# Two cross-attention stages and two mixture-of-experts layers over 1024 tokens

A Trainium2 kernel in raw Bass, and a series of changes to it. Each change is traced through the code, then its result is given.

The kernel gives each engine its own instruction stream and orders the streams only by counting semaphores. The first attention runs over four combos of batch and head half: the PE writes rough scores into `flat`, the DVE takes row maxima, the PE then issues ten blocks of exact scores per combo into banks 3 and 4, the ACT exponentiates them into three rotating `pT` slots, and the PE accumulates the outputs in bank 5. The rough scores and maxima of the next combo are interleaved with the blocks of the current one. An eight-expert layer then gathers tokens by one-hot `pick` matrices, scales each expert's output by scores from `gather_scores` and `slot_scores`, and scatters the results back through banks 6 and 7. A masked attention and a 32-expert layer follow, the latter in a hardware loop over three weight slots.

## The inputs

The reference program's inputs, by name, type and shape:

~~~text
x: float32 [2, 512, 128]
ctx_1024: float32 [2, 154, 128]
mask_BxSxS2_bk0: bool [2, 512, 154]
L0_xattn_Wq: float32 [128, 128]
L0_xattn_bq: float32 [128]
L0_xattn_Wk: float32 [128, 128]
L0_xattn_bk: float32 [128]
L0_xattn_Wv: float32 [128, 128]
L0_xattn_bv: float32 [128]
L0_xattn_Wo: float32 [128, 128]
L0_xattn_bo: float32 [128]
L0_ffn_gate_w: float32 [8, 128]
L0_ffn_ln_w: float32 [128]
L0_ffn_ln_b: float32 [128]
L0_ffn_fc1s: float32 [8, 512, 128]
L0_ffn_b1s: float32 [8, 512]
L0_ffn_fc2s: float32 [8, 128, 512]
L0_ffn_b2s: float32 [8, 128]
L1_xattn_W_attn: float32 [128, 256]
L1_ffn_Wr: float32 [128, 32]
L1_ffn_br: float32 [32]
L1_ffn_Wg_s: float32 [128, 64]
L1_ffn_bg_s: float32 [64]
L1_ffn_Wu_s: float32 [128, 64]
L1_ffn_bu_s: float32 [64]
L1_ffn_Wd_s: float32 [64, 128]
L1_ffn_bd_s: float32 [128]
L1_ffn_Wg: float32 [32, 128, 64]
L1_ffn_bg: float32 [32, 64]
L1_ffn_Wu: float32 [32, 128, 64]
L1_ffn_bu: float32 [32, 64]
L1_ffn_Wd: float32 [32, 64, 128]
L1_ffn_bd: float32 [32, 128]
~~~

## The kernel

This version passes the check below. Parts that the changes do not touch are left out, as marked.

~~~python
from contextlib import ExitStack
import numpy as np
import concourse.bass as bass
from concourse import mybir
P = 128
D = 128
B, S = 2, 512
T = B * S // P
TB = T // B
SK = 154
HEADS, DH = 16, 8
HH = HEADS // 2
FLAT = HH * SK
NBLK = -(-FLAT // P)
HW = HH * DH
COMBOS = 2 * B
E0, F0 = 8, 512
FT = F0 // P
CAP = B * S // E0
E1, I1, TOP = 32, 64, 8
PAIRS = E1 // 2 + 1
LOOPS = PAIRS // 3
GW = 3 * P + P
REC = GW + 2
EPS = 1e-5
ROUGH_AT = (1, 3, 5, 7)
SECOND_PICKS = {0: (0, 2), 1: (2, 5), 2: (5, T)}
VGROUPS = ((0, 4), (4, 8), (8, NBLK))
SHIFTS = [28, 24, 20, 16, 12, 8, 4, 0]
MASKED = -3.0e38
NOSLOT = 200.0
F32 = mybir.dt.float32
F32R = mybir.dt.float32r
BF16 = mybir.dt.bfloat16
I32 = mybir.dt.int32
U8 = mybir.dt.uint8
ALU = mybir.AluOpType
ACT = mybir.ActivationFunctionType
AX = mybir.AxisListType
PACK = {}
_at = 0
for _name, _width in (("ident", P), ("headmask", HH), ("vmask", NBLK * HH), ("tri", P), ("group", P),
                      ("iota", P), ("jf", len(SHIFTS)), ("cand0", 1), ("bo", D), ("bq", 2), ("bk", 2), ("bv", 1),
                      ("ln_w", 1), ("ln_b", 1), ("bd_s", 1), ("b1", E0 * FT), ("esel", E0), ("row", 1)):
    PACK[_name] = (_at, _at + _width)
    _at += _width
NPACK = _at
def build(nc, x_d, ctx2_d, mask_d, watt_d, ind_d, pack_d, rows_d, gate_d, fc1_d, fc2_d, wout_d, wr_d, rec_d,
          bd_d, out_d):
    with ExitStack() as ctx:
        def sb(name, shape, dt=F32):
            return ctx.enter_context(nc.sbuf_tensor(name, shape, dt))
        def sem(name):
            return ctx.enter_context(nc.semaphore(name))
# ... lines 55 to 67 left out
        bank = ctx.enter_context(nc.psum_tensor("bank", [P, 8, 512], F32))
# ... lines 69 to 83 left out
        def const(name):
            return pack[:, PACK[name][0]:PACK[name][1]]
# ... lines 86 to 88 left out
        arena_a = sb("arena_a", [P, E0 * T * P], F32R)
        qa, qb, ka, kb = lay(arena_a, ([P, 2, S], [P, 2, S], [P, 2, NBLK * P], [P, 2, NBLK * P]))
        pickT, = lay(arena_a, ([P, E0, T * P],))
        arena_b = sb("arena_b", [P, T * E0 * P], F32R)
# ... lines 93 to 96 left out
        arena_c = sb("arena_c", [P, 8192])
        vraw, vaug, pT = lay(arena_c, ([P, NBLK, D], [P, B, 2, NBLK, P], [P, 3, S]))
        ind = pT[HW:HW + HH, :, :].rearrange("p a b -> p (a b)")[:, 0:NBLK * P]
        ygT, hid, aff, left, wsel, wrow, slotT, sm = lay(arena_c, (
            [P, E0 * P], [P, 2, FT, P], [P, T, E1], [P, T, E1], [P, T, E1],
# ... lines 102 to 111 left out
        rstd = sb("rstd", [P, 2, TB])
        neghalf = sb("neghalf", [P, TB])
        warm = sb("warm", [P, 1])
        onesrow = sb("onesrow", [1, P])
        onesb = sb("onesb", [P, P], BF16)
# ... lines 117 to 161 left out
        def f32(ap):
            return ap.bitcast(F32)
        L = {n: sem("ld_" + n) for n in ("x0", "x1", "ctx2", "watt", "pack", "rows", "gate", "fc1", "fc2", "mask", "wout", "wr", "bd", "ind")}
        names = """var_ready rstd_ready consts_ready xn_ready xnT_psum xnT_ready q_psum qhi_ready qlo_ready k_psum
        kT_ready khi_ready klo_ready ka_first kb_ind expanded v_psum vraw_ready vaug_ready rough_done max_done
        mT_psum mT_ready score_psum exp_done pv_done o_psum osb_ready rsum_done att_ready attT_ready proj_psum xbo_ready
        pad_zero ones_ready sm_filled x1_ready y0_ready y0T_psum y0T_ready logit_psum lgsub_ready lgexp_ready sc_ready screp_ready srep_psum srep_ready
        count_ready ok_ready nok_psum delta_ready prefix_ready cand_ready thr_psum gteq_ready pre_psum slot_ready
        pick_ready yh_ready yhi_ready ylo_ready res_ready gath_psum ygT_ready wrow_psum wrow_ready w_psum w_ready
        esel_ready slotT_psum slotT_ready slotb_psum fc1_psum hid_ready schi_ready sclo_ready
        fc2_psum ohi_ready olo_ready pickT_ready scat_psum scT_ready back_psum x2_ready
        y2_ready y2T_psum y2T_ready s1_psum keep_ready sm_ready negmax_ready p1_ready srec_ready p1T_psum p1T_ready
        cw_psum cw_ready r1_psum r1_ready o1_psum x3_ready y3_ready y3T_psum y3T_ready y3hi_ready y3lo_ready
        lr_psum aff_ready wsel_ready wT_psum whi_ready w3_ready w3ones_ready bdhi_ready bdlo_ready rec_ready0 rec_ready1 rec_ready2 split_ready
        bias_ready rec_asked split_begun gate_psum upw_psum sil_ready gu_ready hh_ready hhi_ready hlo_ready down_done y_psum yT_ready
        warm_done outT_psum out_ready stored dve_chain""".split()
        Z = {n: sem(n) for n in names}
        block = ctx.enter_context(nc.Block())
        def indicators(copy, b, g):
            v = vaug[:, b, g, :, :].rearrange("p i (a h d) -> p i a h d", a=2, h=HH)
            mask_ = const("vmask").rearrange("p (i h) -> p i h", i=NBLK)
            copy(v[:, :, 1 - g], mask_[:, :, :, None].broadcast_to([P, NBLK, HH, DH])).then_inc(Z["ones_ready"], 1)
        @block.sync
        def _(sp):
# ... lines 186 to 212 left out
        def _(pool):
            rstds = [0]
            def rsqrt():
                rstds[0] += 1
                pool.wait_ge(Z["var_ready"], rstds[0])
                h = (rstds[0] - 1) % 2
                pool.tensor_tensor(rstd[:, h], vareps[:, h], neghalf[:, :], ALU.pow).then_inc(Z["rstd_ready"], 1)
            pool.memset(neghalf[:, :], -0.5).then_inc(Z["consts_ready"], 1)
            pool.memset(onesrow[:, :], 1.0).then_inc(Z["consts_ready"], 1)
            pool.memset(onesb[:, :], 1.0).then_inc(Z["consts_ready"], 1)
# ... lines 223 to 229 left out
            def expand(dst, src, c, rows):
                b, g = c // 2, c % 2
                expansions[0] += 1
                if expansions[0] > 1:
                    pool.wait_ge(Z["expanded"], expansions[0] - 1)
                pool.tensor_tensor(dst[0:rows, c % 2, 0:FLAT].rearrange("p (h k) -> p h k", h=HH),
                                   f32(src[0:rows, g, b, None, :]).broadcast_to([rows, HH, SK]),
                                   const("headmask")[0:rows, :, None].broadcast_to([rows, HH, SK]),
                                   ALU.mult).then_inc(Z["expanded"], 1)
            def values(b):
                pool.wait_ge(Z["vraw_ready"], 3 * (b + 1))
                for g in range(2):
                    v = vaug[:, b, g, :, :].rearrange("p i (a h d) -> p i a h d", a=2, h=HH)
                    pool.tensor_tensor(v[:, :, g], vraw[:, :, g * HW:(g + 1) * HW].rearrange("p i (h d) -> p i h d", h=HH),
                                       vm[:, :, :, None].broadcast_to([P, NBLK, HH, DH]), ALU.mult)\
                        .then_inc(Z["vaug_ready"], 1)
            vm = const("vmask").rearrange("p (i h) -> p i h", i=NBLK)
            pool.wait_ge(Z["klo_ready"], 1)
            expand(kb, klo, 0, HW)
            expand(ka, khi, 1, P)
            expand(kb, klo, 1, HW)
            pool.wait_ge(Z["expanded"], 3)
            values(0)
            rsqrt()
            for g in range(2):
                indicators(pool.tensor_copy, 1, g)
            for c in range(2, COMBOS):
                if c == 2:
                    pool.wait_ge(L["x0"], 16)
                    pool.wait_ge(L["x1"], 16)
                    pool.tensor_tensor(x1[:, :, :], x[:, :, :], const("bo")[:, None, :].broadcast_to([P, T, D]),
                                       ALU.add).then_inc(Z["xbo_ready"], 1)
                pool.wait_ge(Z["o_psum"], c - 1)
                expand(ka, khi, c, P)
                expand(kb, klo, c, HW)
                if c == 2:
                    values(1)
            pool.wait_ge(L["mask"], 16)
            rsqrt()
            rsqrt()
            rsqrt()
            rsqrt()
            pool.wait_ge(Z["y0_ready"], 2 * TB)
            pool.tensor_tensor(res[:, :, :], x1[:, :, :], y0[:, :, :], ALU.add).then_inc(Z["res_ready"], 1)
            pool.memset(sm[:, :, :], MASKED).then_inc(Z["sm_filled"], 1)
# ... lines 275 to 293 left out
            def split_lo(u):
                pool.tensor_tensor(wlo[:, u, :], rec[:, u, 0:3 * P], f32(whi[:, u, 0:3 * P]), ALU.subtract)\
                    .then_inc(Z["split_ready"], 1)
# ... lines 297 to 318 left out
        def _(dve):
# ... lines 320 to 342 left out
            def norm(src, dst, t0, done):
                center(measure(src, t0), src, dst, t0, done)
# ... lines 345 to 352 left out
            dve.tensor_tensor(ka[:, 0, 0:FLAT].rearrange("p (h k) -> p h k", h=HH),
                              f32(khi[:, 0, 0, None, :]).broadcast_to([P, HH, SK]),
                              const("headmask")[:, :, None].broadcast_to([P, HH, SK]), ALU.mult)\
                .then_inc(Z["ka_first"], 1)
            def q_lo(c):
                dve.wait_ge(Z["qhi_ready"], 2 * c + 2)
                dve.scalar_tensor_tensor(qa[HW:P, c % 2, :], bank[HW:P, 6, :], const("bq")[HW:P, c % 2:c % 2 + 1],
                                         f32(qa[HW:P, c % 2, :]), ALU.add, ALU.subtract)\
                    .then_inc(Z["qlo_ready"], 1)
            def maxima(c, i):
                n = c * TB + i
                c0 = 3 * 512 * (i % 2) if c == 0 else 0
                dve.wait_ge(Z["rough_done"], n + 1)
                dve.tensor_reduce(smax[:, n, :], flat[:, c0:c0 + FLAT].rearrange("p (h k) -> p h k", h=HH), AX.X, ALU.max)\
                    .then_inc(Z["max_done"], 1)
            def normalise(c, c0=0, c1=S):
                g = c % 2
                own, other = slice(g * HW, (g + 1) * HW), slice((1 - g) * HW, (2 - g) * HW)
                dve.wait_ge(Z["osb_ready"], c + 1)
                if c >= 2:
                    dve.wait_ge(Z["attT_ready"], 1)
                dve.reciprocal(att[own, c0:c1], osb[other, c0:c1]).then_inc(Z["rsum_done"], 1)
                dve.wait_ge(Z["rsum_done"], c + 1 + (c0 > 0))
                dve.tensor_tensor(att[own, c0:c1], osb[own, c0:c1], att[own, c0:c1], ALU.mult)\
                    .then_inc(Z["att_ready"], 1)
            def residual(b, c0=0, c1=S):
                dve.wait_ge(Z["proj_psum"], b + 1 + (c0 > 0))
                dve.wait_ge(Z["xbo_ready"], 1)
                v = x1[:, b * TB:(b + 1) * TB, :].rearrange("p t d -> p (t d)")[:, c0:c1]
                dve.tensor_tensor(v, bank[:, 5 if c0 else 7, c0:c1], v, ALU.add).then_inc(Z["x1_ready"], 1)
            q_lo(0)
            for i in range(TB):
                maxima(0, i)
            dve.tensor_copy(trib[:, :], const("tri")).then_inc(Z["consts_ready"], 1)
            dve.tensor_copy(groupb[:, :], const("group")).then_inc(Z["consts_ready"], 1)
            def logit_bank(b):
                return bank[:, (2, 6)[b], 0:TB * E0].rearrange("p (t e) -> p t e", t=TB)
# ... lines 390 to 393 left out
                dve.tensor_tensor(lg[:, ts], logit_bank(b), small[:, 0, ts, None].broadcast_to([P, TB, E0]), ALU.subtract)\
                    .then_inc(Z["lgsub_ready"], 1)
            def gate_scores(b):
                ts = slice(b * TB, (b + 1) * TB)
                dve.wait_ge(Z["lgexp_ready"], b + 1)
                link(dve.tensor_reduce(small[:, 1, ts], lg[:, ts], AX.X, ALU.add))
                link(dve.reciprocal(small[:, 2, ts], small[:, 1, ts]))
                dve.tensor_tensor(sc[:, ts], lg[:, ts], small[:, 2, ts, None].broadcast_to([P, TB, E0]), ALU.mult)\
                    .then_inc(Z["sc_ready"], 1)
                dve.wait_ge(Z["sc_ready"], b + 1)
                dve.tensor_copy(screp[:, ts], sc[:, ts, :, None].broadcast_to([P, TB, E0, P // E0]))\
                    .then_inc(Z["screp_ready"], 1)
            for c in range(COMBOS):
                if c + 1 < COMBOS:
                    q_lo(c + 1)
                    for i in range(TB):
                        if c and i == 1:
                            normalise(c - 1)
                        maxima(c + 1, i)
                        if c == 0 and i == 1:
                            dve.wait_ge(L["x1"], 16)
                            norm(x, xn, TB, "xn_ready")
                    if c == 2:
                        residual(0)
            normalise(2)
            dve.wait_ge(Z["x1_ready"], 1)
            norm(x1, y0, 0, "y0_ready")
            dve.wait_ge(Z["y0_ready"], TB)
            norm(y0, xn, 0, "yh_ready")
            gate_shift(0)
            dve.wait_ge(L["mask"], 16)
            dve.tensor_scalar(keep[:, :, :], mask[:, :, :], 0.0, None, ALU.is_equal).then_inc(Z["keep_ready"], 1)
            gate_scores(0)
            for c0, c1 in ((0, S // 2), (S // 2, S)):
                normalise(COMBOS - 1, c0, c1)
            for c0, c1 in ((0, S // 2), (S // 2, S)):
                residual(1, c0, c1)
# ... lines 431 to 486 left out
            def picks_turned(e):
                for b in range(B):
                    if b and e >= 2:
                        low_out(e - 2)
                    dve.wait_ge(Z["slotb_psum"], 2 * e + b + 1)
                    dve.tensor_scalar(pickT[:, e, b * S:(b + 1) * S], bank[:, 5, :], const("row"), None, ALU.is_equal)\
                        .then_inc(Z["pickT_ready"], 1)
            def slot_scores(g):
                dve.wait_ge(Z["w_psum"], g + 1)
                n = E0 // 2
                dve.tensor_copy(wslot[:, g * n:(g + 1) * n], bank[:, 1, 0:n]).then_inc(Z["w_ready"], 1)
            def low_out(e):
                dve.wait_ge(Z["ohi_ready"], e + 1)
# ... lines 500 to 555 left out
            for b in range(B):
                cs = slice(b * S, (b + 1) * S)
                dve.wait_ge(Z["y3hi_ready"], b + 1)
                dve.tensor_tensor(y3lo[:, cs], bank[:, b, :], f32(y3hi[:, cs]), ALU.subtract).then_inc(Z["y3lo_ready"], 1)
            def low_weights(b):
                cs = slice(b * S, (b + 1) * S)
                dve.wait_ge(Z["whi_ready"], b + 1)
                dve.tensor_tensor(w3[E1:2 * E1, cs], bank[0:E1, 6 + b, :], f32(w3[0:E1, cs]), ALU.subtract)\
                    .then_inc(Z["w3_ready"], 1)
            for b in range(B):
                ts = slice(b * TB, (b + 1) * TB)
# ... lines 567 to 610 left out
        def _(act):
# ... lines 612 to 619 left out
            def turned(b):
                act.wait_ge(Z["xnT_psum"], b + 1)
                act.copy(xnT[:, b * S:(b + 1) * S], bank[:, 6, :]).then_inc(Z["xnT_ready"], 1)
            def queries(c):
                act.wait_ge(Z["q_psum"], c + 1)
                bq = const("bq")[:, c % 2:c % 2 + 1]
                act.activation(qa[:, c % 2, :], bank[:, 6, :], ACT.Identity, bias=bq).then_inc(Z["qhi_ready"], 1)
                act.activation(qb[0:HW, c % 2, :], bank[0:HW, 6, :], ACT.Identity, bias=bq[0:HW])\
                    .then_inc(Z["qhi_ready"], 1)
            def values(b, r):
                if b and r == 0:
                    act.wait_ge(Z["vaug_ready"], 2 * b)
                i0, i1 = VGROUPS[r]
                act.wait_ge(Z["v_psum"], 3 * b + r + 1)
                act.copy(vraw[:, i0:i1, :].rearrange("p i d -> p (i d)"), bank[:, 6, 0:(i1 - i0) * P])\
                    .then_inc(Z["vraw_ready"], 1)
            def minus_max(c):
                act.wait_ge(Z["mT_psum"], c + 1)
                act.mul(qb[HW:HW + HH, c % 2, :], bank[0:HH, 7, :], -1.0).then_inc(Z["mT_ready"], 1)
# ... lines 639 to 642 left out
            def outputs(c):
                act.wait_ge(Z["o_psum"], c + 1)
                if c:
                    act.wait_ge(Z["att_ready"], c)
                act.copy(osb[:, :], bank[:, 5, :]).then_inc(Z["osb_ready"], 1)
            def gate_input(b):
                act.wait_ge(Z["y0T_psum"], b + 1)
                act.copy(xnT[:, b * S:(b + 1) * S], bank[:, b, :]).then_inc(Z["y0T_ready"], 1)
# ... lines 651 to 654 left out
            def gate_rows(b):
                act.wait_ge(Z["srep_psum"], b + 1)
                act.copy(srep[:, b * S:(b + 1) * S], bank[:, 3 + b, :]).then_inc(Z["srep_ready"], 1)
            turned(0)
            queries(0)
            act.wait_ge(L["ind"], 16)
            act.wait_ge(Z["pad_zero"], 2)
# ... lines 662 to 668 left out
            for c in range(COMBOS):
                for i in range(NBLK):
                    n = c * NBLK + i
                    act.wait_ge(Z["score_psum"], n + 1)
                    if n >= 3:
                        act.wait_ge(*((Z["o_psum"], (n - 2) // NBLK) if (n - 2) % NBLK == 0 else
                                      (Z["pv_done"], n - 2 - (n - 3) // NBLK)))
                    elif n == 0:
                        act.wait_ge(Z["kb_ind"], 2)
                    act.activation(pT[:, n % 3, :], bank[:, 3 + n % 2, :], ACT.Exp, scale=float(DH) ** -0.5)\
                        .then_inc(Z["exp_done"], 1)
                    if c and i == 0:
                        outputs(c - 1)
                    if c + 1 < COMBOS and i == 0:
                        queries(c + 1)
                    if c == 3 and i == 7:
                        gate_input(0)
                    if c == 0 and i == 8:
                        turned(1)
                    if c == 1 and i in (2, 4, 6):
                        values(1, i // 2 - 1)
                    if c == 2 and i == 5:
                        with_bias(0)
                    if c + 1 < COMBOS and i == 8:
                        minus_max(c + 1)
            gate_exp(0)
            outputs(COMBOS - 1)
            gate_rows(0)
            for c0, c1 in ((0, S // 2), (S // 2, S)):
# ... lines 698 to 700 left out
            gate_rows(1)
            act.wait_ge(Z["cw_psum"], 1)
            act.copy(cwa[:, :, :].rearrange("p b d -> p (b d)"), bank[:, 0, 0:B * D])
            act.copy(cwb[:, :, :].rearrange("p b d -> p (b d)"), bank[0:SK - P, 0, B * D:2 * B * D])\
                .then_inc(Z["cw_ready"], 1)
            act.wait_ge(Z["yh_ready"], T)
            act.copy(yhi[:, :, :], xn[:, :, :]).then_inc(Z["yhi_ready"], 1)
            act.wait_ge(Z["sc_ready"], 2)
            act.copy(schl[:, :, 0:E0], sc[:, :, :]).then_inc(Z["schi_ready"], 1)
            act.copy(esel[:, :].rearrange("p (e j) -> p e j", e=E0), ident[0:E0, 0:E0, None].broadcast_to([E0, E0, P]))\
                .then_inc(Z["esel_ready"], 1)
            act.activation(warm[:, :], neghalf[:, 0:1], ACT.Gelu_apprx_tanh).then_inc(Z["warm_done"], 1)
            act.wait_ge(Z["warm_done"], 1)
            for b in range(B):
                act.wait_ge(Z["slotT_psum"], b + 1)
                act.copy(slotT[:, b * S:(b + 1) * S], bank[0:E0, 6 + b, :]).then_inc(Z["slotT_ready"], 1)
            def gathered(g):
                cs = slice(g * S, (g + 1) * S)
                act.wait_ge(Z["gath_psum"], g + 1)
                act.activation(ygT[:, cs], bank[:, 0, :], ACT.Identity, bias=const("ln_b"), scale=const("ln_w"))\
                    .then_inc(Z["ygT_ready"], 1)
            def gathered_scores(g):
                cs = slice(g * S, (g + 1) * S)
                act.wait_ge(Z["wrow_psum"], g + 1)
                act.copy(wrow[:, cs], bank[0:2 * E0, 1, :]).then_inc(Z["wrow_ready"], 1)
            def high_out(e):
                act.wait_ge(Z["fc2_psum"], e + 1)
                act.wait_ge(Z["w_ready"], 1 + 2 * e // E0)
                act.activation(ohi[:, e, :], bank[:, 4, 0:D], ACT.Copy, scale=wslot[:, e:e + 1])\
                    .then_inc(Z["ohi_ready"], 1)
# ... lines 731 to 748 left out
            for b in range(B):
                act.wait_ge(Z["y2T_psum"], b + 1)
                act.copy(xnT[:, b * S:(b + 1) * S], bank[:, 6 + b, :]).then_inc(Z["y2T_ready"], 1)
            for b in range(B):
                act.wait_ge(Z["negmax_ready"], b + 1)
                for t in range(b * TB, (b + 1) * TB):
                    act.activation(sm[:, t, :], sm[:, t, :], ACT.Exp, bias=negmax[:, t:t + 1],
                                   accum_out=ssum[:, t:t + 1]).then_inc(Z["p1_ready"], 1)
            for b in range(B):
                act.wait_ge(Z["p1T_psum"], b + 1)
                act.copy(pTa[:, b, :], bank[:, b, :]).then_inc(Z["p1T_ready"], 1)
                act.copy(pTb[:, b, :], bank[0:SK - P, 3 + 2 * b, :]).then_inc(Z["p1T_ready"], 1)
            act.activation(warm[:, :], neghalf[:, 0:1], ACT.Sigmoid).then_inc(Z["warm_done"], 1)
            for b in range(B):
                act.wait_ge(Z["y3T_psum"], b + 1)
                act.copy(xnT[:, b * S:(b + 1) * S], bank[:, b, :]).then_inc(Z["y3T_ready"], 1)
                act.copy(y3hi[:, b * S:(b + 1) * S], bank[:, b, :]).then_inc(Z["y3hi_ready"], 1)
            for b in range(B):
                act.wait_ge(Z["lr_psum"], b + 1)
                act.activation(aff[:, b * TB:(b + 1) * TB, :].rearrange("p t e -> p (t e)"),
                               bank[:, 3 + 2 * b, 0:TB * E1], ACT.Sigmoid).then_inc(Z["aff_ready"], 1)
            def silu(k, c, u):
                act.wait_ge(Z["gate_psum"], k + 1)
                act.activation(sil[:, c, :], bank[:, c, :], ACT.Silu, bias=bias[:, u, 0:1]).then_inc(Z["sil_ready"], 1)
            def high_hidden(k, c, free=True):
                act.wait_ge(Z["hh_ready"], k + 1)
                if free:
                    act.wait_ge(Z["down_done"], k - 1)
                act.copy(hhi[:, c, :], hh[:, c, :]).then_inc(Z["hhi_ready"], 1)
            def act_step(k, c, u, free=True):
                act.wait_ge(Z["hh_ready"], k - 1)
                silu(k, c, u)
                high_hidden(k - 1, 1 - c, free)
            silu(0, 0, 0)
            for b in range(B):
                act.wait_ge(Z["wT_psum"], b + 1)
                act.copy(w3[0:E1, b * S:(b + 1) * S], bank[0:E1, 6 + b, :]).then_inc(Z["whi_ready"], 1)
            silu(1, 1, 0)
            high_hidden(0, 0, free=False)
            act_step(2, 0, 1, free=False)
            with act.Fori(0, LOOPS) as m:
                for u in range(3):
                    for c in range(2):
                        act_step(m * 6 + (2 * u + 3 + c), 1 - c, (u + 1 + c) % 3)
            act_step(2 * PAIRS - 1, 1, (PAIRS - 1) % 3)
            high_hidden(2 * PAIRS - 1, 1)
            for b in range(B):
                if b == 0:
                    act.wait_ge(Z["down_done"], 2 * PAIRS - 1)
                else:
# ... lines 799 to 802 left out
        def _(pe):
            def turn(dst, src, n=P):
                return pe.transpose(dst, src, ident[0:n, 0:n])
# ... lines 806 to 816 left out
            def turned(b):
# ... lines 818 to 821 left out
                ins.then_inc(Z["xnT_psum"], 1)
            def queries(c):
                b, g = c // 2, c % 2
                take6(Z["qlo_ready"], c + 1)
                pe.wait_ge(Z["xnT_ready"], b + 1)
                pe.matmul(bank[:, 6, :], watt[:, g, :], xnT[:, b * S:(b + 1) * S], start=True, stop=True)\
                    .then_inc(Z["q_psum"], 1)
            def values(b, r):
                take6(Z["vraw_ready"], 3 * b + r + 1)
                i0, i1 = VGROUPS[r]
                for i in range(i0, i1):
                    o = (P * i) % SK
                    ins = pe.matmul(bank[:, 6, (i - i0) * D:(i - i0 + 1) * D], ctx2[:, b, o:o + P], watt[:, 4, :],
                                    start=True, stop=True)
                ins.then_inc(Z["v_psum"], 1)
            chunks = ((0, 512), (512, 1024), (1024, FLAT))
            def rough(c, i):
                n = c * TB + i
                c0 = 0
                if c:
                    pe.wait_ge(Z["max_done"], n)
                else:
                    c0 = 3 * 512 * (i % 2)
                    if i >= 2:
                        pe.wait_ge(Z["max_done"], i - 1)
                if i == 0:
                    pe.wait_ge(Z["qlo_ready"], c + 1)
                    if c:
                        pe.wait_ge(Z["expanded"], 2 * c)
                    else:
                        pe.wait_ge(Z["ka_first"], 1)
                for k0, k1 in chunks:
                    ins = pe.matmul(flat[:, c0 + k0:c0 + k1], qa[:, c % 2, i * P:(i + 1) * P], ka[:, c % 2, k0:k1],
                                    start=True, stop=True)
                ins.then_inc(Z["rough_done"], 1)
            def maxima(c):
                pe.wait_ge(Z["max_done"], TB * (c + 1))
                if c:
                    pe.wait_ge(Z["mT_ready"], c)
                if c == 3:
                    pe.wait_ge(Z["x1_ready"], 1)
                for i in range(TB):
                    ins = turn(bank[0:HH, 7, i * P:(i + 1) * P], smax[:, c * TB + i, :])
                ins.then_inc(Z["mT_psum"], 1)
            def scores(c, i):
                n = c * NBLK + i
                if n >= 2:
                    pe.wait_ge(Z["exp_done"], n - 1)
                if i == 0:
                    pe.wait_ge(Z["qhi_ready"], 2 * c + 2)
                    pe.wait_ge(Z["mT_ready"], c + 1)
                    pe.wait_ge(Z["expanded"], 2 * c + 1)
                    if c == 0:
                        pe.wait_ge(Z["kb_ind"], 2)
                        pe.wait_ge(Z["pad_zero"], 2)
                cols = slice(i * P, (i + 1) * P)
                pe.matmul(bank[:, 3 + n % 2, :], ka[:, c % 2, cols], qa[:, c % 2, :], start=True, stop=False)
                pe.matmul(bank[:, 3 + n % 2, :], kb[0:HW + HH, c % 2, cols], qb[0:HW + HH, c % 2, :],
                          start=False, stop=True).then_inc(Z["score_psum"], 1)
            def attend(c, i):
                b, g, n = c // 2, c % 2, c * NBLK + i
                if i == 0:
                    pe.wait_ge(Z["vaug_ready"], 2 * (b + 1))
                    pe.wait_ge(Z["ones_ready"], 2 * (b + 1))
                    if c:
                        pe.wait_ge(Z["osb_ready"], c)
                pe.wait_ge(Z["exp_done"], n + 1)
                ins = pe.matmul(bank[:, 5, :], vaug[:, b, g, i, :], pT[:, n % 3, :], start=(i == 0),
                                stop=(i == NBLK - 1))
                ins.then_inc(Z["o_psum"] if i == NBLK - 1 else Z["pv_done"], 1)
            def project(b):
                pe.wait_ge(Z["mT_ready"], 3 + b)
                for i in range(TB):
                    half = b and i >= TB // 2
                    pe.wait_ge(Z["attT_ready"], b + 1 + half)
                    ins = pe.matmul(bank[:, 5 if half else 7, i * P:(i + 1) * P], attT[:, i * P:(i + 1) * P],
                                    watt[:, 5, :], start=True, stop=True)
                    if i == TB - 1 or (b and i == TB // 2 - 1):
                        ins.then_inc(Z["proj_psum"], 1)
            def gate_turn(b):
# ... lines 902 to 905 left out
            def logits(b):
                pe.wait_ge(L["gate"], 16)
                pe.wait_ge(Z["y0T_ready"], b + 1)
                for i in range(TB):
                    t = b * TB + i
                    ins = pe.matmul(bank[:, (2, 6)[b], i * E0:(i + 1) * E0], xnT[:, t * P:(t + 1) * P], gate[:, :],
                                    start=True, stop=True)
                ins.then_inc(Z["logit_psum"], 1)
            def score_rows(b):
                pe.wait_ge(Z["screp_ready"], b + 1)
                for i in range(TB):
                    ins = turn(bank[:, 3 + b, i * P:(i + 1) * P], screp[:, b * TB + i].rearrange("p e j -> p (e j)"))
                ins.then_inc(Z["srep_psum"], 1)
            turned(0)
            queries(0)
            rough(0, 0)
            for r in range(3):
                rough(0, r + 1)
                values(0, r)
            maxima(0)
            scores(0, 0)
            for c in range(COMBOS):
                for i in range(NBLK):
                    if c * NBLK + i + 1 < COMBOS * NBLK:
                        scores(c + (i + 1) // NBLK, (i + 1) % NBLK)
                    if c + 1 < COMBOS:
                        if i == 0:
                            queries(c + 1)
                        if i in ROUGH_AT:
                            rough(c + 1, ROUGH_AT.index(i))
                    if c == 0 and i == 8:
                        turned(1)
                    if c == 1 and i in (2, 4, 6):
                        values(1, i // 2 - 1)
                    if c == 2 and i == 7:
                        project(0)
                    if c == 3 and i == 6:
                        gate_turn(0)
                    if c == 3 and i == 8:
                        logits(0)
                    if c + 1 < COMBOS and i == 8:
                        maxima(c + 1)
                    attend(c, i)
            score_rows(0)
            project(1)
            gate_turn(1)
            logits(1)
            score_rows(1)
            pe.wait_ge(L["wout"], 16)
            for b in range(B):
                pe.matmul(bank[:, 0, b * D:(b + 1) * D], ctx2[:, b, 0:P], wout[:, 0, :], start=True, stop=True)
                ins = pe.matmul(bank[0:SK - P, 0, (B + b) * D:(B + b + 1) * D], ctx2[:, b, P:SK], wout[:, 0, :],
                                start=True, stop=True)
            ins.then_inc(Z["cw_psum"], 1)
            pe.wait_ge(Z["consts_ready"], 5)
# ... lines 961 to 972 left out
            for t in range(T - 1):
                n = T - 1 - t
                for k in range(2):
                    pe.matmul(pv[:, k, t + 1:, :], onesb[:, :], gteq[:, k, t, None, :].broadcast_to([P, n, E0]),
                              start=False, stop=(t == T - 2 and k == 1))
            for t in range(T):
                ins = pe.matmul(bank[:, 7, 0:E0], onesb[:, :], gteq[:, 0, t, :], start=(t == 0), stop=(t == T - 1))
# ... lines 980 to 982 left out
            pe.wait_ge(L["rows"], 16)
            pe.wait_ge(Z["slot_ready"], 1)
            for b in range(B):
                for i in range(TB):
                    ins = turn(bank[0:E0, 6 + b, i * P:(i + 1) * P], slot[:, b * TB + i, :])
                ins.then_inc(Z["slotT_psum"], 1)
            pe.wait_ge(Z["ylo_ready"], 1)
            pe.wait_ge(Z["sclo_ready"], 1)
            def gather(g, t0, t1):
                n = E0 // 2
                if g and t0 == 0 and t1:
                    pe.wait_ge(Z["ygT_ready"], g)
                for t in range(t0, t1):
                    pe.wait_ge(Z["pick_ready"], T * g + t + 1)
                    to = pick[:, t, g * n:(g + 1) * n, :].rearrange("p e s -> p (e s)")
                    pe.matmul(bank[:, 0, :], yhi[:, t, :], to, start=(t == 0), stop=False)
                    ins = pe.matmul(bank[:, 0, :], ylo[:, t, :], to, start=False, stop=(t == T - 1))
                    if t == T - 1:
                        ins.then_inc(Z["gath_psum"], 1)
            def gather_scores(g):
                n = E0 // 2
                if g:
                    pe.wait_ge(Z["w_ready"], g)
                for t in range(T):
                    ins = pe.matmul(bank[0:2 * E0, 1, :], schl[:, t, :],
                                    pick[:, t, g * n:(g + 1) * n, :].rearrange("p e s -> p (e s)"),
                                    start=(t == 0), stop=(t == T - 1))
                ins.then_inc(Z["wrow_psum"], 1)
            def slot_scores(g):
                n = E0 // 2
                pe.wait_ge(Z["wrow_ready"], g + 1)
                for j in range(n):
                    e = g * n + j
                    ins = pe.matmul(bank[:, 1, j:j + 1], wrow[:, e * P:(e + 1) * P],
                                    const("esel")[0:2 * E0, e:e + 1], start=True, stop=True)
                ins.then_inc(Z["w_psum"], 1)
            def slots_of(e, b):
                pe.wait_ge(Z["slotT_ready"], b + 1)
                pe.wait_ge(Z["esel_ready"], 1)
                if e or b:
                    pe.wait_ge(Z["pickT_ready"], 2 * e + b)
                pe.matmul(bank[:, 5, :], esel[:, e * P:(e + 1) * P], slotT[:, b * S:(b + 1) * S],
                          start=True, stop=True).then_inc(Z["slotb_psum"], 1)
# ... lines 1026 to 1033 left out
            def second_layer(e):
                pe.wait_ge(Z["hid_ready"], FT * (e + 1))
                if e:
                    pe.wait_ge(Z["olo_ready"], e)
                pe.matmul(bank[:, 4, 0:D], onesrow[:, :], rows[0:1, e * D:(e + 1) * D], start=True, stop=False)
                for f in range(FT):
                    ins = pe.matmul(bank[:, 4, 0:D], hid[:, e % 2, f, :], fc2[:, e, f, :], start=False,
                                    stop=(f == FT - 1))
                ins.then_inc(Z["fc2_psum"], 1)
            def scatter(e):
                pe.wait_ge(Z["olo_ready"], e + 1)
                pe.wait_ge(Z["pickT_ready"], 2 * (e + 1))
                for b in range(B):
                    cs = slice(b * S, (b + 1) * S)
                    pe.matmul(bank[:, 6 + b, :], ohi[:, e, :], pickT[:, e, cs], start=(e == 0), stop=False)
                    ins = pe.matmul(bank[:, 6 + b, :], olo[:, e, :], pickT[:, e, cs], start=False, stop=(e == E0 - 1))
                    if e == E0 - 1:
                        ins.then_inc(Z["scat_psum"], 1)
            gather(0, 0, T)
            for e in range(E0 + 2):
                if e < E0:
                    slots_of(e, 0)
                    first_layer(e)
                    slots_of(e, 1)
                if e >= 2:
                    scatter(e - 2)
                if e == 0:
                    gather_scores(0)
                if e in (1, E0 // 2):
                    slot_scores(2 * e // E0)
                if 1 <= e <= E0:
                    second_layer(e - 1)
                gather(1, *SECOND_PICKS.get(e - 1, (0, 0)))
                if e == E0 // 2 - 1:
                    gather_scores(1)
            for b in range(B):
                pe.wait_ge(Z["scT_ready"], b + 1)
                for i in range(TB):
                    ins = turn(bank[:, b, i * P:(i + 1) * P], xnT[:, (b * TB + i) * P:(b * TB + i + 1) * P])
                ins.then_inc(Z["back_psum"], 1)
            pe.wait_ge(L["wr"], 16)
            tile = lambda b, i: slice((b * TB + i) * P, (b * TB + i + 1) * P)
            for b in range(B):
                pe.wait_ge(Z["y2_ready"], TB * (b + 1))
                for i in range(TB):
                    ins = turn(bank[:, 6 + b, i * P:(i + 1) * P], xn[:, b * TB + i, :])
                ins.then_inc(Z["y2T_psum"], 1)
# ... lines 1081 to 1110 left out
            for b in range(B):
# ... lines 1112 to 1116 left out
                ins.then_inc(Z["lr_psum"], 1)
            def gate_and_up(c, u):
                cs = slice(c * S, (c + 1) * S)
                for j in range(2):
                    w = slice(j * P, (j + 1) * P)
                    d = bank[:, 2 * j + c, :]
                    pe.matmul(d, whi[:, u, w], y3hi[:, cs], start=True, stop=False)
                    pe.matmul(d, whi[:, u, w], y3lo[:, cs], start=False, stop=False)
                    ins = pe.matmul(d, wlo[:, u, w], y3hi[:, cs], start=False, stop=True)
                    if j == 0:
                        ins.then_inc(Z["gate_psum"], 1)
            def router_weights(c, u):
                pe.matmul(bank[:, 4 + c, :], whi[0:3 * E1, u, 3 * P:GW], w3[:, c * S:(c + 1) * S],
                          start=True, stop=True).then_inc(Z["upw_psum"], 1)
            pe.wait_ge(Z["split_ready"], 1)
            pe.wait_ge(Z["y3lo_ready"], 1)
            gate_and_up(0, 0)
            for b in range(B):
                pe.wait_ge(Z["wsel_ready"], b + 1)
                for i in range(TB):
                    ins = turn(bank[0:E1, 6 + b, i * P:(i + 1) * P], wsel[:, b * TB + i, :])
                ins.then_inc(Z["wT_psum"], 1)
            pe.wait_ge(Z["w3ones_ready"], 1)
            pe.wait_ge(Z["bdlo_ready"], 1)
            for b in range(B):
                cs = slice(b * S, (b + 1) * S)
                if b:
                    pe.wait_ge(Z["y3lo_ready"], 2)
                    gate_and_up(1, 0)
                pe.wait_ge(Z["w3_ready"], b + 1)
                router_weights(b, 0)
                pe.matmul(bank[:, 6 + b, :], bdhi[:, :], w3[0:2 * E1, cs], start=True, stop=False,
                          skip_group_check=True)
                pe.matmul(bank[:, 6 + b, :], bdlo[:, :], w3[0:E1, cs], start=False, stop=False,
                          skip_group_check=True)
            def down(k, c, u, last=False):
                pe.wait_ge(Z["hhi_ready"], k + 1)
                w = slice(2 * P, 3 * P)
                d = bank[:, 6 + c, :]
                pe.matmul(d, whi[:, u, w], hhi[:, c, :], start=False, stop=False, skip_group_check=True)
                pe.matmul(d, wlo[:, u, w], hhi[:, c, :], start=False, stop=False, skip_group_check=True)
                pe.wait_ge(Z["hlo_ready"], k + 1)
                ins = pe.matmul(d, whi[:, u, w], hlo[:, c, :], start=False, stop=last, skip_group_check=True)
                ins.then_inc(Z["y_psum"] if last else Z["down_done"], 1)
            with pe.Fori(0, LOOPS) as m:
                for u in range(3):
                    for c in range(2):
# ... lines 1164 to 1166 left out
                        pe.wait_ge(Z["hh_ready"], k - 1)
                        gate_and_up(c, (u + 1) % 3)
                        router_weights(c, (u + 1) % 3)
                        down(k - 2, c, u)
            u = (PAIRS - 1) % 3
            pe.wait_ge(Z["split_ready"], PAIRS)
            for c in range(2):
                pe.wait_ge(Z["hh_ready"], 2 * PAIRS - 3 + c)
                gate_and_up(c, u)
                router_weights(c, u)
                down(2 * PAIRS - 4 + c, c, (u + 2) % 3)
# ... lines 1178 to 1185 left out
def constants():
    p = np.arange(P)
    c = {"ident": np.eye(P)}
    c["headmask"] = (p[:, None] % (HH * DH) // DH == np.arange(HH)).astype(np.float32)
    pair = P * np.arange(NBLK)[None, :, None] + p[:, None, None]
    c["vmask"] = (pair // SK == np.arange(HH)).astype(np.float32).reshape(P, NBLK * HH)
    c["tri"] = (p[:, None] < p[None, :]).astype(np.float32)
    c["group"] = (p[:, None] // 16 == p[None, :] // 16).astype(np.float32)
# ... lines 1194 to 1210 left out
def kernel(**inputs):
# ... lines 1212 to 1218 left out
    twice = lambda v, g: np.concatenate([v[g * HW:(g + 1) * HW]] * 2)
    ind = (np.arange(NBLK * P)[None, :] // SK == np.arange(HH)[:, None]).astype(np.float32)
    vectors = {"bq": np.stack([twice(i["L0_xattn_bq"], g) for g in range(2)], axis=1),
               "bk": np.stack([twice(i["L0_xattn_bk"], g) for g in range(2)], axis=1),
# ... lines 1223 to 1258 left out
    args = [nc.dram_tensor(k, v.shape, mybir.dt.from_np(v.dtype), kind="ExternalInput").ap()
            for k, v in arrays.items()]
    out = nc.dram_tensor("out_0", (P, T, D), F32, kind="ExternalOutput").ap()
# ... lines 1262 to 1265 left out
~~~

## The check

Each version is built for the chip and then run in the instruction-level simulator with its race detector on. The run must end, and the outputs must be finite and agree with the reference within bounds. A version can fail by a data race (a PSUM bank conflict among them), a semaphore race, a deadlock, NaN or inf, wrong values, a read of memory that it has not written, or a refusal by the build. The simulator fills memory that was never written with NaN and refuses most reads of bytes that still belong to an earlier tile.

## Change 1, to the kernel above

This one passes the check and is taken as given; a later change starts from it.

~~~diff
--- before.py
+++ after.py
@@ -23,7 +23,7 @@
 GW = 3 * P + P
 REC = GW + 2
 EPS = 1e-5
-ROUGH_AT = (1, 3, 5, 7)
+ROUGH_AT = (2, 3, 5, 7)
 SECOND_PICKS = {0: (0, 2), 1: (2, 5), 2: (5, T)}
 VGROUPS = ((0, 4), (4, 8), (8, NBLK))
 SHIFTS = [28, 24, 20, 16, 12, 8, 4, 0]
~~~

## Change 2, on top of change 1

~~~diff
--- before.py
+++ after.py
@@ -23,7 +23,7 @@
 GW = 3 * P + P
 REC = GW + 2
 EPS = 1e-5
-ROUGH_AT = (2, 3, 5, 7)
+ROUGH_AT = (2, 4, 6, 7)
 SECOND_PICKS = {0: (0, 2), 1: (2, 5), 2: (5, T)}
 VGROUPS = ((0, 4), (4, 8), (8, NBLK))
 SHIFTS = [28, 24, 20, 16, 12, 8, 4, 0]
@@ -1129,9 +1129,9 @@
                 pe.matmul(bank[:, 4 + c, :], whi[0:3 * E1, u, 3 * P:GW], w3[:, c * S:(c + 1) * S],
                           start=True, stop=True).then_inc(Z["upw_psum"], 1)
             pe.wait_ge(Z["split_ready"], 1)
-            pe.wait_ge(Z["y3lo_ready"], 1)
-            gate_and_up(0, 0)
-            for b in range(B):
+            for b in range(B):
+                pe.wait_ge(Z["y3lo_ready"], b + 1)
+                gate_and_up(b, 0)
                 pe.wait_ge(Z["wsel_ready"], b + 1)
                 for i in range(TB):
                     ins = turn(bank[0:E1, 6 + b, i * P:(i + 1) * P], wsel[:, b * TB + i, :])
@@ -1140,10 +1140,7 @@
             pe.wait_ge(Z["bdlo_ready"], 1)
             for b in range(B):
                 cs = slice(b * S, (b + 1) * S)
-                if b:
-                    pe.wait_ge(Z["y3lo_ready"], 2)
-                    gate_and_up(1, 0)
-                pe.wait_ge(Z["w3_ready"], b + 1)
+                pe.wait_ge(Z["w3_ready"], 2 * (b + 1))
                 router_weights(b, 0)
                 pe.matmul(bank[:, 6 + b, :], bdhi[:, :], w3[0:2 * E1, cs], start=True, stop=False,
                           skip_group_check=True)
~~~

This change moves two `rough` calls one block later, puts `gate_and_up(b, 0)` ahead of the `wsel` transposes for each `b`, and raises the `w3_ready` threshold to `2 * (b + 1)`. Two things are to be checked: whether banks 1 and 3 have been read out when `gate_and_up(1, 0)` writes them, and whether the increments of `w3_ready` reach every count now awaited.

`gate_and_up(1, 0)` writes `bank[:, 2 * j + c, :]`, which is banks 1 and 3. Bank 1 held the turned `y3` of batch 1: the ACT copies it twice, and the DVE's subtraction, which waits for `y3hi_ready` at 2, raises `y3lo_ready` to the 2 that the PE awaits. Bank 3 held batch 0's logits, read by the Sigmoid into `aff`; the first trip's `wsel_ready` wait stands before the call. The `y3lo_ready` wait moved here asks for no count beyond reach.

`w3_ready` is raised only in `low_weights(b)`, by 1 per call. It reads bank `6 + b` of eight, so `b` is 0 or 1, and one call per batch gives 2. The PE now asks for 2 at `b == 0` and 4 at `b == 1`.

The first wait is met, since both `wT_psum` increments precede it, and `router_weights(0, 0)` takes `upw_psum` to 1. The second is never met: `router_weights(1, 0)` and the PE's `Fori` stay unissued. `upw_psum` stays at 1 and `gate_psum` at 2, while the ACT's `silu(2, ...)` wants 3. The version deadlocks.

Verdict: it deadlocks.

Result: the version deadlocked.

~~~text
DeadlockException: Deadlock detected!
simulate(): machine quiescent with 16 timeline(s) still parked — deadlock:
  The program has branches, so an instruction said to be still to come may never run.
  Core 0: PE is stuck at I-2291 (Matmult, kernel.py:1129): w3_ready (Sem225) is 2 and must be >= 4. Everything found on this core that adds to it has run; DVE I-864 (TensorTensor, kernel.py:563) is the last in program order.
  Core 0: DVE is stuck at I-872 (TensorScalarPtr, kernel.py:586): upw_psum (Sem237) is 1 and must be >= 2. PE I-2291 (Matmult, kern
~~~

## Change 3, to the kernel above

This one passes the check and is taken as given; a later change starts from it.

~~~diff
--- before.py
+++ after.py
@@ -23,7 +23,7 @@
 GW = 3 * P + P
 REC = GW + 2
 EPS = 1e-5
-ROUGH_AT = (1, 3, 5, 7)
+ROUGH_AT = (1, 3, 6, 7)
 SECOND_PICKS = {0: (0, 2), 1: (2, 5), 2: (5, T)}
 VGROUPS = ((0, 4), (4, 8), (8, NBLK))
 SHIFTS = [28, 24, 20, 16, 12, 8, 4, 0]
@@ -710,7 +710,6 @@
             act.copy(esel[:, :].rearrange("p (e j) -> p e j", e=E0), ident[0:E0, 0:E0, None].broadcast_to([E0, E0, P]))\
                 .then_inc(Z["esel_ready"], 1)
             act.activation(warm[:, :], neghalf[:, 0:1], ACT.Gelu_apprx_tanh).then_inc(Z["warm_done"], 1)
-            act.wait_ge(Z["warm_done"], 1)
             for b in range(B):
                 act.wait_ge(Z["slotT_psum"], b + 1)
                 act.copy(slotT[:, b * S:(b + 1) * S], bank[0:E0, 6 + b, :]).then_inc(Z["slotT_ready"], 1)
@@ -758,7 +757,6 @@
                 act.wait_ge(Z["p1T_psum"], b + 1)
                 act.copy(pTa[:, b, :], bank[:, b, :]).then_inc(Z["p1T_ready"], 1)
                 act.copy(pTb[:, b, :], bank[0:SK - P, 3 + 2 * b, :]).then_inc(Z["p1T_ready"], 1)
-            act.activation(warm[:, :], neghalf[:, 0:1], ACT.Sigmoid).then_inc(Z["warm_done"], 1)
             for b in range(B):
                 act.wait_ge(Z["y3T_psum"], b + 1)
                 act.copy(xnT[:, b * S:(b + 1) * S], bank[:, b, :]).then_inc(Z["y3T_ready"], 1)
@@ -779,11 +777,10 @@
                 act.wait_ge(Z["hh_ready"], k - 1)
                 silu(k, c, u)
                 high_hidden(k - 1, 1 - c, free)
-            silu(0, 0, 0)
-            for b in range(B):
+            for b in range(B):
+                silu(b, b, 0)
                 act.wait_ge(Z["wT_psum"], b + 1)
                 act.copy(w3[0:E1, b * S:(b + 1) * S], bank[0:E1, 6 + b, :]).then_inc(Z["whi_ready"], 1)
-            silu(1, 1, 0)
             high_hidden(0, 0, free=False)
             act_step(2, 0, 1, free=False)
             with act.Fori(0, LOOPS) as m:
@@ -992,6 +989,7 @@
                 n = E0 // 2
                 if g and t0 == 0 and t1:
                     pe.wait_ge(Z["ygT_ready"], g)
+                    pe.wait_ge(Z["w_ready"], g)
                 for t in range(t0, t1):
                     pe.wait_ge(Z["pick_ready"], T * g + t + 1)
                     to = pick[:, t, g * n:(g + 1) * n, :].rearrange("p e s -> p (e s)")
@@ -1063,9 +1061,9 @@
                     slot_scores(2 * e // E0)
                 if 1 <= e <= E0:
                     second_layer(e - 1)
+                if e == 3:
+                    gather_scores(1)
                 gather(1, *SECOND_PICKS.get(e - 1, (0, 0)))
-                if e == E0 // 2 - 1:
-                    gather_scores(1)
             for b in range(B):
                 pe.wait_ge(Z["scT_ready"], b + 1)
                 for i in range(TB):
@@ -1129,9 +1127,9 @@
                 pe.matmul(bank[:, 4 + c, :], whi[0:3 * E1, u, 3 * P:GW], w3[:, c * S:(c + 1) * S],
                           start=True, stop=True).then_inc(Z["upw_psum"], 1)
             pe.wait_ge(Z["split_ready"], 1)
-            pe.wait_ge(Z["y3lo_ready"], 1)
-            gate_and_up(0, 0)
-            for b in range(B):
+            for b in range(B):
+                pe.wait_ge(Z["y3lo_ready"], b + 1)
+                gate_and_up(b, 0)
                 pe.wait_ge(Z["wsel_ready"], b + 1)
                 for i in range(TB):
                     ins = turn(bank[0:E1, 6 + b, i * P:(i + 1) * P], wsel[:, b * TB + i, :])
@@ -1140,9 +1138,6 @@
             pe.wait_ge(Z["bdlo_ready"], 1)
             for b in range(B):
                 cs = slice(b * S, (b + 1) * S)
-                if b:
-                    pe.wait_ge(Z["y3lo_ready"], 2)
-                    gate_and_up(1, 0)
                 pe.wait_ge(Z["w3_ready"], b + 1)
                 router_weights(b, 0)
                 pe.matmul(bank[:, 6 + b, :], bdhi[:, :], w3[0:2 * E1, cs], start=True, stop=False,
~~~

## Change 4, to the kernel above

~~~diff
--- before.py
+++ after.py
@@ -23,7 +23,7 @@
 GW = 3 * P + P
 REC = GW + 2
 EPS = 1e-5
-ROUGH_AT = (1, 3, 5, 7)
+ROUGH_AT = (2, 4, 6, 8)
 SECOND_PICKS = {0: (0, 2), 1: (2, 5), 2: (5, T)}
 VGROUPS = ((0, 4), (4, 8), (8, NBLK))
 SHIFTS = [28, 24, 20, 16, 12, 8, 4, 0]
~~~

This change has the PE issue the four `rough` calls of the next combo at blocks 2, 4, 6 and 8 instead of 1, 3, 5 and 7. Two things are to be checked: whether `rough(c + 1, 3)` is issued before `maxima(c + 1)` in block 8, and whether the `attT_ready` wait of `project(0)` can be met by `normalise(1)` with the later `rough` calls.

Inside one trip of the PE's block loop the `ROUGH_AT` test comes before `turned(1)`, `project(0)` and `maxima(c + 1)`. At `i == 8` the PE therefore queues `rough(c + 1, 3)` first. `maxima(c + 1)` then waits for `max_done` at `TB * (c + 2)`, whose last increment is the DVE's `tensor_reduce` behind `rough_done` at the same count. For combo 3 it also waits for `x1_ready`: `residual(0)` follows the DVE's `maxima(3, 3)` and needs `proj_psum` at 1, raised by `project(0)` in block 7. Both producers precede `maxima(3)` on the PE.

`project(0)` runs at `c == 2`, block 7. The DVE places `normalise(1)` after `maxima(3, 0)` and before `maxima(3, 1)`, so it depends on the `rough` of block 2 alone and not on those of blocks 4, 6 and 8. Its `osb_ready` count of 2 comes from `outputs(1)` at the ACT's `i == 0`, ahead of `with_bias(0)` at `i == 5`. `rough(3, 0)` needs `expanded` at 6, behind `o_psum` at 2 from `attend(1, 9)`, and `qlo_ready` at 4, behind block 0's `queries(3)`. Thus `att_ready` reaches 2 without anything from block 7, and no circle forms.

Verdict: it passes the check.

Result: the version passed the check.

## Change 5, on top of change 3

~~~diff
--- before.py
+++ after.py
@@ -23,7 +23,7 @@
 GW = 3 * P + P
 REC = GW + 2
 EPS = 1e-5
-ROUGH_AT = (1, 3, 6, 7)
+ROUGH_AT = (0, 2, 4, 6)
 SECOND_PICKS = {0: (0, 2), 1: (2, 5), 2: (5, T)}
 VGROUPS = ((0, 4), (4, 8), (8, NBLK))
 SHIFTS = [28, 24, 20, 16, 12, 8, 4, 0]
@@ -259,7 +259,7 @@
                     pool.wait_ge(L["x1"], 16)
                     pool.tensor_tensor(x1[:, :, :], x[:, :, :], const("bo")[:, None, :].broadcast_to([P, T, D]),
                                        ALU.add).then_inc(Z["xbo_ready"], 1)
-                pool.wait_ge(Z["o_psum"], c - 1)
+                pool.wait_ge(Z["score_psum"], (c - 1) * NBLK)
                 expand(ka, khi, c, P)
                 expand(kb, klo, c, HW)
                 if c == 2:
@@ -403,9 +403,9 @@
                 dve.wait_ge(Z["sc_ready"], b + 1)
                 dve.tensor_copy(screp[:, ts], sc[:, ts, :, None].broadcast_to([P, TB, E0, P // E0]))\
                     .then_inc(Z["screp_ready"], 1)
+            q_lo(1)
             for c in range(COMBOS):
                 if c + 1 < COMBOS:
-                    q_lo(c + 1)
                     for i in range(TB):
                         if c and i == 1:
                             normalise(c - 1)
@@ -413,6 +413,8 @@
                         if c == 0 and i == 1:
                             dve.wait_ge(L["x1"], 16)
                             norm(x, xn, TB, "xn_ready")
+                    if c + 2 < COMBOS:
+                        q_lo(c + 2)
                     if c == 2:
                         residual(0)
             normalise(2)
@@ -679,8 +681,10 @@
                         .then_inc(Z["exp_done"], 1)
                     if c and i == 0:
                         outputs(c - 1)
-                    if c + 1 < COMBOS and i == 0:
-                        queries(c + 1)
+                    if n == 0:
+                        queries(1)
+                    if c + 2 < COMBOS and i == NBLK - 1:
+                        queries(c + 2)
                     if c == 3 and i == 7:
                         gate_input(0)
                     if c == 0 and i == 8:
@@ -710,6 +714,7 @@
             act.copy(esel[:, :].rearrange("p (e j) -> p e j", e=E0), ident[0:E0, 0:E0, None].broadcast_to([E0, E0, P]))\
                 .then_inc(Z["esel_ready"], 1)
             act.activation(warm[:, :], neghalf[:, 0:1], ACT.Gelu_apprx_tanh).then_inc(Z["warm_done"], 1)
+            act.wait_ge(Z["warm_done"], 1)
             for b in range(B):
                 act.wait_ge(Z["slotT_psum"], b + 1)
                 act.copy(slotT[:, b * S:(b + 1) * S], bank[0:E0, 6 + b, :]).then_inc(Z["slotT_ready"], 1)
@@ -757,6 +762,7 @@
                 act.wait_ge(Z["p1T_psum"], b + 1)
                 act.copy(pTa[:, b, :], bank[:, b, :]).then_inc(Z["p1T_ready"], 1)
                 act.copy(pTb[:, b, :], bank[0:SK - P, 3 + 2 * b, :]).then_inc(Z["p1T_ready"], 1)
+            act.activation(warm[:, :], neghalf[:, 0:1], ACT.Sigmoid).then_inc(Z["warm_done"], 1)
             for b in range(B):
                 act.wait_ge(Z["y3T_psum"], b + 1)
                 act.copy(xnT[:, b * S:(b + 1) * S], bank[:, b, :]).then_inc(Z["y3T_ready"], 1)
@@ -777,10 +783,11 @@
                 act.wait_ge(Z["hh_ready"], k - 1)
                 silu(k, c, u)
                 high_hidden(k - 1, 1 - c, free)
-            for b in range(B):
-                silu(b, b, 0)
+            silu(0, 0, 0)
+            for b in range(B):
                 act.wait_ge(Z["wT_psum"], b + 1)
                 act.copy(w3[0:E1, b * S:(b + 1) * S], bank[0:E1, 6 + b, :]).then_inc(Z["whi_ready"], 1)
+            silu(1, 1, 0)
             high_hidden(0, 0, free=False)
             act_step(2, 0, 1, free=False)
             with act.Fori(0, LOOPS) as m:
@@ -921,13 +928,12 @@
                 values(0, r)
             maxima(0)
             scores(0, 0)
+            queries(1)
             for c in range(COMBOS):
                 for i in range(NBLK):
                     if c * NBLK + i + 1 < COMBOS * NBLK:
                         scores(c + (i + 1) // NBLK, (i + 1) % NBLK)
                     if c + 1 < COMBOS:
-                        if i == 0:
-                            queries(c + 1)
                         if i in ROUGH_AT:
                             rough(c + 1, ROUGH_AT.index(i))
                     if c == 0 and i == 8:
@@ -942,6 +948,8 @@
                         logits(0)
                     if c + 1 < COMBOS and i == 8:
                         maxima(c + 1)
+                    if c + 2 < COMBOS and i == NBLK - 1:
+                        queries(c + 2)
                     attend(c, i)
             score_rows(0)
             project(1)
@@ -989,7 +997,6 @@
                 n = E0 // 2
                 if g and t0 == 0 and t1:
                     pe.wait_ge(Z["ygT_ready"], g)
-                    pe.wait_ge(Z["w_ready"], g)
                 for t in range(t0, t1):
                     pe.wait_ge(Z["pick_ready"], T * g + t + 1)
                     to = pick[:, t, g * n:(g + 1) * n, :].rearrange("p e s -> p (e s)")
@@ -1061,8 +1068,6 @@
                     slot_scores(2 * e // E0)
                 if 1 <= e <= E0:
                     second_layer(e - 1)
-                if e == 3:
-                    gather_scores(1)
                 gather(1, *SECOND_PICKS.get(e - 1, (0, 0)))
             for b in range(B):
                 pe.wait_ge(Z["scT_ready"], b + 1)
@@ -1138,7 +1143,7 @@
             pe.wait_ge(Z["bdlo_ready"], 1)
             for b in range(B):
                 cs = slice(b * S, (b + 1) * S)
-                pe.wait_ge(Z["w3_ready"], b + 1)
+                pe.wait_ge(Z["w3_ready"], 2 * (b + 1))
                 router_weights(b, 0)
                 pe.matmul(bank[:, 6 + b, :], bdhi[:, :], w3[0:2 * E1, cs], start=True, stop=False,
                           skip_group_check=True)
~~~

This change issues `queries` and `rough` earlier, gates `expand` on `score_psum`, restores the warm-up steps and `silu` order, drops a `w_ready` wait and `gather_scores(1)`, and raises the `w3_ready` threshold. Two things are to be checked: whether `wrow_psum` reaches the count that the second `gathered_scores` awaits, and whether `w3_ready` reaches `2 * (b + 1)` for both values of `b`.

`gather_scores` is the only function that raises `wrow_psum`, by 1 per call. After the diff the `e` loop calls it once, as `gather_scores(0)` at `e == 0`; the call under `if e == 3:` is gone. The count ends at 1. `gathered_scores(1)` waits for `g + 1`, which is 2, and its copy is what would take `wrow_ready` to 2.

The ACT stops at that wait with every later `high_out` behind it. The DVE's `low_out` then lacks `ohi_ready`, and the PE's `scatter` lacks `olo_ready`. The PE cannot get past `e == 4` either way, because `slot_scores(2 * e // E0)` is `slot_scores(1)` there and waits for `wrow_ready` at 2. The PE needs the ACT's copy, and the ACT needs a PE matmul that no line issues: a deadlock.

`w3_ready` is a second fault. `low_weights(b)` adds 1 for each of two batches, giving 2, while `2 * (b + 1)` asks for 4 at `b == 1`. That wait stands on the PE after the whole `e` loop, so the missing `wrow_psum` is met first.

Verdict: it deadlocks.

Result: the version deadlocked.

~~~text
DeadlockException: Deadlock detected!
simulate(): machine quiescent with 18 timeline(s) still parked — deadlock:
  core 0 I-1209: parked on SemWait { wait: SyncWait { sync_type: semaphore, id: 178, ant_name: Some("wrow_psum"), wait_mode: sem_ge_imm, wait_value: Some(2), wait_reg: None }, receive_overhead_ns: 8 }
  core 0 I-1211: parked on DeviceAcquire { device: Engine { engine: Activation, component: WAIT_STAGE }, role: OTHER, parts: DeviceParts { mask: 65535, mode: 0 } }
  core 0 I-173: parked on SemWait { wait: SyncWait { sync_type: semaphore, id: 178, ant_name: Some("wrow_psum"), wait_mode: sem_ge_imm, wait_value: Some(2), wait_reg: None }, receive_overhead_ns: 8 }
[cut]
~~~
